# A change to a kernel

A Trainium2 kernel in raw Bass. Each change is traced through the code before it is run; then its result is given, and at the end why.

## The inputs

From the reference program:

~~~python
kernel_name = 'mk_xattn_ffn_d4_seqx_r4_8c924f'
~~~

The reference program's inputs, by name, type and shape:

~~~text
x: float32 [2, 1024, 256]
ctx_1024: float32 [2, 77, 256]
mask_BxS2_bf0: bool [2, 77]
mask_Bx1xSxS2_fk0: float32 [2, 1, 1024, 77]
L0_xattn_Wq: float32 [256, 256]
L0_xattn_bq: float32 [256]
L0_xattn_Wk: float32 [256, 256]
L0_xattn_bk: float32 [256]
L0_xattn_Wv: float32 [256, 256]
L0_xattn_bv: float32 [256]
L0_xattn_Wo: float32 [256, 256]
L0_xattn_bo: float32 [256]
L0_ffn_kernel: bfloat16 [256, 256]
L0_ffn_input_scale: float32 [1]
L0_ffn_kernel_scale: float32 [1]
L0_ffn_bias: bfloat16 [256]
L1_xattn_Wq: float32 [1024, 256]
L1_xattn_Wk: float32 [1024, 256]
L1_xattn_Wv: float32 [1024, 256]
L1_xattn_Wu: float32 [256, 1024]
L1_xattn_bu: float32 [256]
L1_xattn_qn_w: float32 [64]
L1_xattn_qn_b: float32 [64]
L1_xattn_kn_w: float32 [64]
L1_xattn_kn_b: float32 [64]
L1_ffn_router_w: float32 [8, 256]
L1_ffn_w1: float32 [8, 1024, 256]
L1_ffn_w2: float32 [8, 256, 1024]
L2_xattn_w1: float32 [256, 1024]
L2_xattn_b1: float32 [1024]
L2_xattn_w2: float32 [1024, 256]
L2_xattn_b2: float32 [256]
L2_xattn_g1: float32 [256]
L2_xattn_beta1: float32 [256]
L2_xattn_g2: float32 [256]
L2_xattn_beta2: float32 [256]
L2_xattn_g3: float32 [256]
L2_xattn_beta3: float32 [256]
L2_ffn_wg: float32 [256, 8]
L2_ffn_w1: float32 [8, 256, 512]
L2_ffn_w3: float32 [8, 256, 512]
L2_ffn_w2: float32 [8, 512, 256]
L3_xattn_Wq: float32 [256, 256]
L3_xattn_bq: float32 [256]
L3_xattn_Wk: float32 [256, 256]
L3_xattn_bk: float32 [256]
L3_xattn_Wv: float32 [256, 256]
L3_xattn_bv: float32 [256]
L3_xattn_Wo: float32 [256, 256]
L3_xattn_bo: float32 [256]
L3_ffn_clip_x: float32 [1]
L3_ffn_clip_down: float32 [1]
L3_ffn_w_gate: float32 [704, 256]
L3_ffn_w_up: float32 [704, 256]
L3_ffn_w_down: float32 [256, 704]
~~~

## The kernel

This version passes the check below. Parts that the changes do not touch are left out, as marked.

~~~python
from contextlib import ExitStack
import concourse.bass as bass
from concourse import mybir
F32 = mybir.dt.float32
F32R = mybir.dt.float32r
BF16 = mybir.dt.bfloat16
I32 = mybir.dt.int32
U8 = mybir.dt.uint8
ALU = mybir.AluOpType
ACT = mybir.ActivationFunctionType
AX = mybir.AxisListType
RMAX = bass.bass_isa.ReduceOp.max
P = 128
D = 256
KC = D // P
T = 2048
NT = T // P
# ... lines 18 to 20 left out
NG = NT // G
# ... lines 22 to 28 left out
EPS = 1e-5
E = 8
# ... lines 31 to 39 left out
    def __init__(self, nc, ctx, i):
        def sb(name, shape, dt=F32):
            return ctx.enter_context(nc.sbuf_tensor("ww_" + name, shape, dt))
        self.nc, self.i = nc, i
        sem = Semaphores(nc, ctx, "ww_")
        self.wq, self.wk, self.wv = (sb(n, [P, KC, WC * P]) for n in ("wq", "wk", "wv"))
        self.wq_hi, self.wq_lo = sb("wq_hi", [P, KC, WC * P], F32R), sb("wq_lo", [P, KC, WC * P], F32R)
        self.wo, self.cols, self.bo = sb("wo", [P, WC, D]), sb("cols", [P, 4]), sb("bo", [1, D])
        self.mean = sb("mean", [P, 2, KC, H])
        self.qk_loaded, self.rest_loaded, self.chain_sem = sem("qk_loaded"), sem("rest_loaded"), sem("chain")
        self.rest = 0
# ... lines 51 to 57 left out
        self.rest = 48
# ... lines 59 to 72 left out
        part = weights[step % 4 // 2][:, step % 2, :] if step < 4 else weights[(step - 1) % 4 // 2][:, (step - 1) % 2, :]
# ... lines 74 to 90 left out
    scale, width = WIDE ** -0.5, 2 * KEYS
    with ExitStack() as ctx:
        def sb(name, shape, dt=F32):
            return ctx.enter_context(nc.sbuf_tensor("L1_" + name, shape, dt))
        sem = Semaphores(nc, ctx, "L1_")
# ... lines 96 to 101 left out
        qnb, first = sb("qnb", [P, P]), sb("first", [1, P])
        krstd, ktmp, kvar = sb("krstd", [H, CK]), sb("ktmp", [H, CK]), sb("kvar", [H, CK])
        st, mv, pad = sb("st", [P, NT, 6]), sb("mv", [P, NT, 2]), sb("pad", [P, 1])
        var, rstd, tmp = sb("var", [P, NT]), sb("rstd", [P, NT]), sb("tmp", [P, NT])
# ... lines 106 to 110 left out
        mx, den = sb("mx", [P, 3, H]), sb("den", [P, 3, H])
# ... lines 112 to 114 left out
        ps = ctx.enter_context(nc.psum_tensor("L1_ps", [P, 8, BANK], F32))
# ... lines 116 to 118 left out
        cleared, value_psum, value_ready = sem("cleared"), sem("value_psum"), sem("value_ready")
# ... lines 120 to 124 left out
        exp_ready, recip_ready, probs_ready = sem("exp_ready"), sem("recip_ready"), sem("probs_ready")
# ... lines 126 to 143 left out
        place = {job: r for r, job in enumerate(ring)}
# ... lines 145 to 570 left out
    def __init__(self, tag, wq, wk, wv, wo, bo, bq, bk, bv, mask, mask_is_bool, beside=None):
        self.tag, self.wq, self.wk, self.wv, self.wo, self.bo = tag, wq, wk, wv, wo, bo
        self.bq, self.bk, self.bv = bq, bk, bv
        self.mask, self.mask_is_bool, self.beside = mask, mask_is_bool, beside
        self.scale = 16 ** -0.5
class Chain:
    def __init__(self, eng, sem, base=0, pad=None):
        self.eng, self.sem, self.base, self.pad, self.n = eng, sem, base, pad, 0
    def __call__(self, ins):
        ins.then_inc(self.sem, 1)
        self.n += 1
    def wait(self):
        if not isinstance(self.base, int) or self.base + self.n:
            self.eng.wait_ge(self.sem, self.base + self.n)
    def wait_apart(self):
        self.wait()
        self(self.eng.memset(self.pad, 0.0))
def spread(ap, axis, shape):
    return ap.unsqueeze(axis).broadcast_to(shape)
class Semaphores:
    def __init__(self, nc, ctx, tag):
        self.nc, self.tag, self.held = nc, tag, []
        ctx.callback(self.clear)
# ... lines 594 to 605 left out
def inverse_sqrt(nc, chain, v, r, t):
    chain(nc.vector.tensor_scalar(t.bitcast(I32), v.bitcast(I32), 1, None, ALU.logical_shift_right))
    chain.wait()
    chain(nc.vector.tensor_scalar(r.bitcast(I32), t.bitcast(I32), -1.0, float(0x5F3759DF), ALU.mult, ALU.add))
    for _ in range(3):
        chain.wait()
        chain(nc.vector.tensor_tensor(t, r, r, ALU.mult))
        chain.wait()
        chain(nc.vector.scalar_tensor_tensor(out=t, in0=t, scalar=-0.5, in1=v, op0=ALU.mult, op1=ALU.mult))
        chain.wait()
        chain(nc.vector.scalar_tensor_tensor(out=r, in0=t, scalar=1.5, in1=r, op0=ALU.add, op1=ALU.mult))
class Norm:
    STEPS = G + 3 + RSQRT_STEPS
    def __init__(self, nc, ctx, tag):
        def sb(name, shape):
            return ctx.enter_context(nc.sbuf_tensor(tag + name, shape, F32))
        self.nc = nc
        self.st, self.mv, self.pad = sb("st", [P, G, 6]), sb("mv", [P, G, 2]), sb("pad", [P, 1])
        self.var, self.rstd, self.tmp = sb("var", [P, G]), sb("rstd", [P, G]), sb("tmp", [P, G])
# ... lines 625 to 642 left out
    lo = c * width // P * P
# ... lines 644 to 657 left out
def fp8_product(nc, k, i):
    with ExitStack() as ctx:
        def sb(name, shape, dt=F32):
            return ctx.enter_context(nc.sbuf_tensor("f8_" + name, shape, dt))
        sem = Semaphores(nc, ctx, "f8_")
# ... lines 663 to 670 left out
        ident = sb("ident", [P, P], BF16)
        st, mv, pad = sb("st", [P, NT, 6]), sb("mv", [P, NT, 2]), sb("pad", [P, 1])
        var, rstd, tmp = sb("var", [P, NT]), sb("rstd", [P, NT]), sb("tmp", [P, NT])
# ... lines 674 to 811 left out
def route(nc, k, tag, hT, router, probs):
    with ExitStack() as ctx:
        def sb(name, shape, dt=F32):
            return ctx.enter_context(nc.sbuf_tensor(tag + name, shape, dt))
        sem = Semaphores(nc, ctx, tag)
# ... lines 817 to 820 left out
        den = sb("rden", [P, NT])
        ps_t = ctx.enter_context(nc.psum_tensor(tag + "ps_rt", [P, KC, GT], F32))
        ps_l = ctx.enter_context(nc.psum_tensor(tag + "ps_rl", [P, NT * E], F32))
# ... lines 824 to 826 left out
        hT_ready, hg_ready, hi_ready = sem("r_hT_ready"), sem("r_hg_ready"), sem("r_hi_ready")
        logits_group, logits_psum = sem("r_logits_group"), sem("r_logits_psum")
        max_ready, shifted, exp_ready, chain_sem = sem("r_max"), sem("r_shifted"), sem("r_exp"), sem("r_chain")
# ... lines 830 to 888 left out
ROWS = T + 2 * P
TILE = 2 * P
TILES = 2 * T // TILE + E - 1
SLOTS = 2 * TILES
LOADS = 2
def top2_experts(nc, k, i):
    with ExitStack() as ctx:
        def sb(name, shape, dt=F32):
            return ctx.enter_context(nc.sbuf_tensor("t2_" + name, shape, dt))
        sem = Semaphores(nc, ctx, "t2_")
        rows = nc.dram_tensor("t2_rows", (ROWS, D), F32, kind="Internal").ap()
        total = nc.dram_tensor("t2_total", (ROWS, D), F32, kind="Internal").ap()
        ps = ctx.enter_context(nc.psum_tensor("t2_ps", [P, 8, BANK], F32))
        experts = sb("experts", [P, TILES], I32)
        index = sb("index", [P, SLOTS], I32)
# ... lines 904 to 1097 left out
def dispatch_to_tiles(nc, k, i, ctx, sem, ps, rows, total, experts, index, slot_gate, experts_ready, index_ready,
                      rows_stored):
    def sb(name, shape, dt=F32):
        return ctx.enter_context(nc.sbuf_tensor("t2d_" + name, shape, dt))
    PAIRS = 2 * NT
# ... lines 1103 to 1105 left out
    probs = sb("probs", [P, NT, E])
    mx, den = sb("mx", [P, NT]), sb("den", [P, NT])
    st, mv = sb("st", [P, NT, 6]), sb("mv", [P, NT, 2])
    var, rstd, tmp, pad = sb("var", [P, NT]), sb("rstd", [P, NT]), sb("tmp", [P, NT]), sb("pad", [P, 1])
    empty = sb("empty", [P, 2, D])
    before8, before, ones = sb("before8", [P, E, E]), sb("before", [P, P]), sb("ones", [P, P], BF16)
    before_b = sb("before_b", [P, P], BF16)
    more, same = sb("more", [P, NT, E * E]), sb("same", [P, NT, E * E])
    rank, sel, picked = sb("rank", [P, NT * E]), sb("sel", [P, NT, E]), sb("picked", [P, (NT + 1) * E], BF16)
    lanes, places, tiles_i = sb("lanes", [P, P]), sb("places", [P, SLOTS]), sb("tiles_i", [P, TILES])
    token, spare = sb("token", [P, NT]), sb("spare", [P, SLOTS])
    count = sb("count", [P, E], I32)
    tiles, first, last = sb("tiles", [P, E]), sb("first", [P, E]), sb("last", [P, E])
    tri, past, expert = sb("tri", [P, E, E]), sb("past", [P, TILES, E]), sb("expert", [P, TILES])
    slot = sb("slot", [P, NT, E])
    pair, both = sb("pair", [P, 2, NT]), sb("both", [P, NT])
    own, gate = sb("own", [P, 2, NT, E]), sb("gate", [P, 2, NT])
    at, hi_i, lo_i = sb("at", [P, PAIRS], I32), sb("hi_i", [P, PAIRS], I32), sb("lo_i", [P, PAIRS], I32)
    hi, lo = sb("hi", [P, PAIRS]), sb("lo", [P, PAIRS])
# ... lines 1125 to 1127 left out
    loaded, h_ready, hT_psum, hT_ready = sem("d_loaded"), sem("d_h_ready"), sem("d_hT_psum"), sem("d_hT_ready")
    logits_psum, shifted, exp_ready = sem("d_logits"), sem("d_shifted"), sem("d_exp")
    iota_ready, cleared = sem("d_iota"), sem("d_cleared")
    picked_ready, order_psum = sem("d_picked"), sem("d_order")
    lane_ready, slots_psum = sem("d_lane"), sem("d_slots")
    chain_sem = sem("d_chain")
    PARTS = 4
    with nc.Block() as block:
        ps_l = ps[:, 4, 0:NT * E]
        ps_o = ps[:, 5, 0:(NT + 1) * E]
# ... lines 1138 to 1151 left out
        def _(pool):
# ... lines 1153 to 1161 left out
            nc.gpsimd.iota(spare[:], [[0, TILES], [P, 2]], base=T + 1, channel_multiplier=1,
                           allow_small_or_imprecise_dtypes=True).then_inc(iota_ready, 1)
        @block.scalar
        def _(act):
# ... lines 1166 to 1169 left out
            nc.scalar.activation(probs[:], probs[:], ACT.Exp).then_inc(exp_ready, 1)
        @block.tensor
        def _(pe):
            def turn(g):
                if g >= 2:
                    pe.wait_ge(hT_ready, g - 1)
# ... lines 1176 to 1184 left out
            for g in range(NG):
                if g + 1 < NG:
                    turn(g + 1)
                pe.wait_ge(hT_ready, g + 1)
# ... lines 1189 to 1207 left out
        def _(dve):
            chain = Chain(dve, chain_sem, 0, pad[:])
# ... lines 1210 to 1229 left out
            wide = [P, NT, E]
            chain(nc.vector.tensor_reduce(mx[:], logits, AX.X, ALU.max))
            chain.wait()
            nc.vector.tensor_tensor(probs[:], logits, spread(mx[:], 2, wide), ALU.subtract).then_inc(shifted, 1)
# ... lines 1234 to 1240 left out
            shape = [P, NT, E, E]
# ... lines 1242 to 1258 left out
            dve.wait_ge(iota_ready, 5)
# ... lines 1260 to 1278 left out
            nc.vector.tensor_scalar(experts[:], expert[:], float(E - 1), None, ALU.min).then_inc(experts_ready, 1)
# ... lines 1280 to 1290 left out
            four = [P, 2, NT, E]
# ... lines 1292 to 1312 left out
            part = PAIRS // PARTS
            for q in range(PARTS):
                ms = slice(q * part, (q + 1) * part)
                nc.vector.tensor_tensor(lane[:, ms, :], spread(lanes[:], 1, [P, part, P]), spread(lo[:, ms], 2, [P, part, P]),
                                        ALU.is_equal).then_inc(lane_ready, 1)
# ... lines 1318 to 1331 left out
BT = NT // B
# ... lines 1333 to 1339 left out
def transformer_block(nc, k, i):
    scale = float(D) ** -0.5
    with ExitStack() as ctx:
        def sb(name, shape, dt=F32):
            return ctx.enter_context(nc.sbuf_tensor("tb_" + name, shape, dt))
        sem = Semaphores(nc, ctx, "tb_")
# ... lines 1346 to 1350 left out
        after = sb("after", [P, P])
# ... lines 1352 to 1362 left out
        mx, nmx, den = sb("mx", [P, 2 * G]), sb("nmx", [P, 2 * G]), sb("den", [P, 2 * G])
        rden = sb("rden", [P, 2 * G])
        ps = ctx.enter_context(nc.psum_tensor("tb_ps", [P, 8, BANK], F32))
# ... lines 1366 to 1381 left out
        def place(q):
# ... lines 1383 to 1393 left out
        def _(pe):
# ... lines 1395 to 1398 left out
            done = {s_taken: 0, c_taken: 0, f_taken: 0}
# ... lines 1400 to 1411 left out
            def attend_self(q):
# ... lines 1413 to 1415 left out
                def scores(u):
# ... lines 1417 to 1420 left out
                    for lo in range(0, keys, BANK):
                        hi = min(keys, lo + BANK)
# ... lines 1423 to 1450 left out
            def turn(q, y, ready, psum_sem):
                pe.wait_ge(y0T_ready, len(normed))
                pe.wait_ge(ready, q + 1)
# ... lines 1454 to 1458 left out
            def attend_context(q):
# ... lines 1460 to 1468 left out
                for u in range(G):
# ... lines 1470 to 1472 left out
                    nc.tensor.transpose(ps[0:KEYS, 4 + u % 2, u // 2 * P:u // 2 * P + P],
                                        pc[:, u, :], k.ident[:]).then_inc(cT_psum, 1)
# ... lines 1475 to 1508 left out
        def _(act):
# ... lines 1510 to 1513 left out
            def attend_self(q):
                b, t0 = place(q)
                n0 = q * G
                def exp(u):
# ... lines 1518 to 1520 left out
                    nc.scalar.activation(p[:, u, 0:keys], src, ACT.Exp, bias=nmx[:, u:u + 1], scale=scale,
                                         accum_out=den[:, u:u + 1]).then_inc(s_exp, 1)
# ... lines 1523 to 1531 left out
            def attend_context(q):
# ... lines 1533 to 1535 left out
                for u in range(G):
                    act.wait_ge(c_max, n0 + u + 1)
                    nc.scalar.activation(pc[:, u, :], ps[:, u, 0:KEYS], ACT.Exp, bias=nmx[:, G + u:G + u + 1],
                                         scale=scale, accum_out=den[:, G + u:G + u + 1]).then_inc(c_exp, 1)
# ... lines 1540 to 1553 left out
        def _(pool):
            chain = Chain(pool, pool_chain)
            def scale_shift(q, y, normed, which, ready):
                own = y[:, q % B]
# ... lines 1558 to 1560 left out
                nc.gpsimd.tensor_tensor(own, own, spread(affine[:, which + 1, :], 1, [P, G, D]), ALU.add
                                        ).then_inc(ready, 1)
                pool.wait_ge(ready, q + 1)
# ... lines 1564 to 1571 left out
            def feed(q):
                b, t0 = place(q)
                scale_shift(q, y3, y3n_ready, 4, y3_ready)
                own = k.x[:, b * BT + t0:b * BT + t0 + G, :]
                nc.gpsimd.tensor_tensor(own, own, y3[:, b], ALU.add).then_inc(x_added, 1)
# ... lines 1577 to 1579 left out
        def _(dve):
# ... lines 1581 to 1585 left out
            def sums_free():
                for ready, groups in normed.items():
                    dve.wait_ge(ready, groups * G)
# ... lines 1589 to 1591 left out
            def attend_self(q):
                b, t0 = place(q)
                n0 = q * G
                def maximum(u):
# ... lines 1596 to 1598 left out
                    own = row[:, t * P:(t + 1) * P]
# ... lines 1600 to 1620 left out
            def attend_context(q):
# ... lines 1622 to 1630 left out
                for u in range(G):
                    c = G + u
                    dve.wait_ge(c_out, n0 + u + 1)
                    chain(nc.vector.reciprocal(rden[:, c:c + 1], den[:, c:c + 1]))
# ... lines 1635 to 1654 left out
CAPACITY = 1024
CHID = 512
CHC = CHID // P
BIT_PAIRS = 15
VALUES = 3
# ... lines 1660 to 1666 stand in the diff
    h = sb("h", [P, NT, D])
    hT = sb("hT", [P, 2, KC, GT])
    rw = sb("rw", [P, KC, E])
    probs = sb("probs", [P, NT, E])
    mx, den = sb("mx", [P, NT]), sb("den", [P, NT])
    st, mv = sb("st", [P, NT, 6]), sb("mv", [P, NT, 2])
# ... lines 1673 to 1713 stand in the diff
                act.wait_ge(hT_psum, g + 1)
                nc.scalar.copy(hT[:, g % 2], ps[:, 2 * (g % 2):2 * (g % 2) + 2, :]).then_inc(hT_ready, 1)
            act.wait_ge(shifted, 1)
            nc.scalar.activation(probs[:], probs[:], ACT.Exp).then_inc(exp_ready, 1)
        @block.tensor
        def _(pe):
            def turn(g):
                if g >= 2:
                    pe.wait_ge(hT_ready, g - 1)
                for u in range(G):
                    t = g * G + u
                    pe.wait_ge(h_ready, t + 1)
                    for kc in range(KC):
                        ins = nc.tensor.transpose(ps[:, 2 * (g % 2) + kc, u * P:(u + 1) * P],
                                                  h[:, t, kc * P:(kc + 1) * P], k.ident[:])
# ... lines 1729 to 1731 left out
            for g in range(NG):
                if g + 1 < NG:
                    turn(g + 1)
                pe.wait_ge(hT_ready, g + 1)
                for u in range(G):
                    t = g * G + u
                    for kc in range(KC):
# ... lines 1739 to 1747 stand in the diff
                    ins = nc.tensor.matmul(out[:, d * E:TE], ones_b[:], marks[:, 0:TE - d * E],
                                           start=False, stop=(d == NT - 1))
                ins.then_inc(done, 1)
            pe.wait_ge(marks_ready, 1)
            nc.tensor.matmul(ps_c[:, 0:E], ones[:], count[:], start=True, stop=True)
            earlier(ps_r, same_b, ranks_psum)
            pe.wait_ge(picked_ready, 1)
            earlier(ps_o, picked, order_psum)
# ... lines 1756 to 1772 stand in the diff
            dve.wait_ge(loaded, 32)
# ... lines 1774 to 1784 stand in the diff
            chain(nc.vector.tensor_reduce(mx[:], logits, AX.X, ALU.max))
            chain.wait()
            nc.vector.tensor_tensor(probs[:], logits, spread(mx[:], 2, wide), ALU.subtract).then_inc(shifted, 1)
            dve.wait_ge(exp_ready, 1)
            chain(nc.vector.tensor_reduce(den[:], probs[:], AX.X, ALU.add))
# ... lines 1790 to 1824 stand in the diff
            chain.wait()
# ... lines 1826 to 1833 stand in the diff
            chain.wait()
            chain(nc.vector.tensor_tensor(s2[:], rest[:], s1[:], ALU.subtract))
            dve.wait_ge(ranks_psum, 1)
            chain(nc.vector.tensor_scalar(need[:], ps_c[:, 0:E], -1.0, float(CAPACITY), ALU.mult, ALU.add))
            chain.wait()
            chain(nc.vector.tensor_tensor(rank[:], ps_r.rearrange("p (t e) -> p t e", e=E), spread(need[:], 1, wide),
                                          ALU.is_lt))
            chain.wait()
            chain(nc.vector.tensor_tensor(same[:], same[:], rank[:].rearrange("p t e -> p (t e)"), ALU.mult))
            chain.wait()
            chain(nc.vector.tensor_tensor(more[:], more[:], same[:], ALU.add))
            chain.wait()
# ... lines 1846 to 1874 stand in the diff
def choice_experts(nc, k, i):
    with ExitStack() as ctx:
        def sb(name, shape, dt=F32):
            return ctx.enter_context(nc.sbuf_tensor("ch_" + name, shape, dt))
        sem = Semaphores(nc, ctx, "ch_")
        rows = nc.dram_tensor("ch_rows", (T, D), F32, kind="Internal").ap()
        total = nc.dram_tensor("ch_total", (T, D), F32, kind="Internal").ap()
        ps = ctx.enter_context(nc.psum_tensor("ch_ps", [P, 8, BANK], F32))
        lo = sb("lo", [P, E, NT])
        place = sb("place", [P, NT, E, MARKS, CSLOTS], BF16)
        index, score = sb("index", [P, E, CSLOTS], I32), sb("score", [P, E, CSLOTS])
        lanes = sb("lanes", [P, P])
# ... lines 1887 to 1894 stand in the diff
        marks, number = sb("marks", [P, MARKS, CSLOTS]), sb("number", [P, CSLOTS])
        hg = sb("hg", [P, 3, G, D])
        hT_hi, hT_lo = sb("hT_hi", [P, 2, KC, GT], F32R), sb("hT_lo", [P, 2, KC, GT], F32R)
        silu, hid = sb("silu", [P, 2, GT]), sb("hid", [P, 2, GT])
# ... lines 1899 to 1907 left out
        w_hi_ready = [sem(f"w_hi_ready{m}") for m in range(3)]
        w_lo_ready = [sem(f"w_lo_ready{m}") for m in range(3)]
        lanes_ready, lane_ready, slots_psum, index_ready = sem("lanes"), sem("lane_ready"), sem("slots"), sem("index_ready")
# ... lines 1911 to 1914 left out
        gu_psum, silu_ready, hid_ready = sem("gu_psum"), sem("silu_ready"), sem("hid_ready")
        hid_hi_ready, hid_lo_ready = sem("hid_hi_ready"), sem("hid_lo_ready")
        y_psum, y_ready = sem("y_psum"), sem("y_ready")
        chain_sem = sem("chain")
# ... lines 1919 to 1930 stand in the diff
            sp.wait_ge(restored, 16)
        @block.gpsimd
        def _(pool):
            def at(s, u):
                return bass.IndirectOffsetOnAxis(ap=index[:, s // TURNS, s % TURNS * G + u:s % TURNS * G + u + 1], axis=0)
            def gather(s):
# ... lines 1937 to 1939 left out
                for u in range(G):
                    nc.gpsimd.indirect_dma_start(out=hg[:, s % 3, u, :], out_offset=None, in_=rows, in_offset=at(s, u)
                                                 ).then_inc(gathered[s % 3], 16)
            def add(s):
                for half in range(2):
# ... lines 1945 to 1948 left out
                    for u in (2 * half, 2 * half + 1):
                        nc.gpsimd.indirect_dma_start(out=total, out_offset=at(s, u), in_=y[:, s % 2, u, :], in_offset=None,
                                                     compute_op=ALU.add).then_inc(added[s % 2], 16)
            nc.gpsimd.iota(lanes[:], [[1, P]], base=0, channel_multiplier=0, allow_small_or_imprecise_dtypes=True
                           ).then_inc(lanes_ready, 1)
            pool.wait_ge(choice_stored, 32)
# ... lines 1955 to 1960 left out
                    add(s - 1)
            add(GROUPS - 1)
        @block.tensor
# ... lines 1964 to 1969 stand in the diff
                    ins = nc.tensor.matmul(ps_t(0)[:, 0:MARKS * CSLOTS], lane[:, e % 2, t, :],
                                           place[:, t, e].rearrange("p v s -> p (v s)"), start=(t == 0), stop=(t == NT - 1))
                ins.then_inc(slots_psum, 1)
            def turn(s):
# ... lines 1974 to 1977 left out
                for u in range(G):
                    for kc in range(KC):
                        ins = nc.tensor.transpose(ps_t(kc)[:, u * P:(u + 1) * P], hg[:, s % 3, u, kc * P:(kc + 1) * P],
                                                  k.ident[:])
                ins.then_inc(hT_psum, 1)
            def layer1(s):
                e, n = s // TURNS, s // TURNS % 2
                pe.wait_ge(hT_lo_ready, s + 1)
                for m in range(2):
                    pe.wait_ge(w_lo_ready[m], e + 1)
                for c in range(CHC):
# ... lines 1989 to 1991 left out
                    cs = slice(c * P, (c + 1) * P)
                    for m, out in enumerate(ps_gu(q)):
# ... lines 1994 to 1998 left out
            def layer2(s):
                e, n = s // TURNS, s // TURNS % 2
                pe.wait_ge(w_lo_ready[2], e + 1)
# ... lines 2002 to 2012 left out
            pe.wait_ge(value_ready, 1)
# ... lines 2014 to 2026 left out
        def _(act):
            def weight_hi(e, m):
                act.wait_ge(w_loaded[m], 16 * (e + 1))
# ... lines 2030 to 2034 left out
                nc.scalar.copy(w_hi[e % 2][m][:], w_in[m][:]).then_inc(w_hi_ready[m], 1)
# ... lines 2036 to 2040 left out
            def hid_round(q):
                act.wait_ge(hid_ready, q + 1)
                if q >= 2 * CHC:
# ... lines 2044 to 2051 stand in the diff
                    q = s * CHC + c
                    act.wait_ge(gu_psum, q + 1)
                    if q >= 2:
                        act.wait_ge(hid_ready, q - 1)
# ... lines 2056 to 2066 left out
        def _(dve):
            chain = Chain(dve, chain_sem)
            def one_hot(e):
                if e >= 2:
                    dve.wait_ge(slots_psum, e - 1)
                nc.vector.tensor_tensor(lane[:, e % 2], spread(lanes[:], 1, [P, NT, P]), spread(lo[:, e, :], 2, [P, NT, P]),
                                        ALU.is_equal).then_inc(lane_ready, 1)
            def table(e):
                dve.wait_ge(slots_psum, e + 1)
                chain(nc.vector.tensor_copy(marks[:].rearrange("p v s -> p (v s)"), ps_t(0)[:, 0:MARKS * CSLOTS]))
# ... lines 2077 to 2081 left out
                chain(nc.vector.tensor_tensor(score[:, e, :], score[:, e, :], marks[:, 2, :], ALU.add))
                chain(nc.vector.tensor_scalar(index[:, e, :], number[:], float(T - 1), None, ALU.min))
                chain.wait()
                dve.sem_inc(index_ready, 1)
            def routed(s):
                dve.wait_ge(gathered[s % 3], 16 * G * (s // 3 + 1))
                own = hg[:, s % 3]
                nc.vector.tensor_tensor(own, own, spread(score[:, s // TURNS, s % TURNS * G:(s % TURNS + 1) * G], 2,
# ... lines 2090 to 2094 left out
            def weight_lo(e, m):
                dve.wait_ge(w_hi_ready[m], e + 1)
                nc.vector.tensor_tensor(w_lo[e % 2][m][:], w_in[m][:], w_hi[e % 2][m][:].bitcast(F32), ALU.subtract
                                        ).then_inc(w_lo_ready[m], 1)
# ... lines 2099 to 2101 left out
                                        hid_hi[:, q // CHC % 2, q % CHC, :].bitcast(F32), ALU.subtract
                                        ).then_inc(hid_lo_ready, 1)
            def take_output(s, half):
                dve.wait_ge(y_psum, 2 * s + half + 1)
# ... lines 2106 to 2115 stand in the diff
            rows_lo(0)
            table(1)
            routed(1)
            for s in range(GROUPS):
# ... lines 2120 to 2147 left out
IC = -(-IH // P)
# ... lines 2149 to 2157 left out
def int8_feed_forward(nc, k, i):
    with ExitStack() as ctx:
        def sb(name, shape, dt=F32):
            return ctx.enter_context(nc.sbuf_tensor("q8_" + name, shape, dt))
# ... lines 2162 to 2180 left out
        sem = Semaphores(nc, ctx, "q8_")
# ... lines 2182 to 2185 left out
        y_psum, y_taken, chain_sem = sem("y_psum"), sem("y_taken"), sem("chain")
# ... lines 2187 to 2215 left out
        def _(act):
            with act.Fori(0, NG) as g:
                for c in range(IC):
                    act.wait_ge(g_psum, g * IC + c + 1)
                    act.wait_ge(hh_ready, 2 + g * IC + c - 1)
                    nc.scalar.activation(silu[:, c % 2, :], ps_g[:, c % 2, :], ACT.Silu,
                                         scale=w_scale[:, 0, c:c + 1]).then_inc(silu_ready, 1)
            act.wait_ge(inverse_ready, 1)
            for g in range(NG):
# ... lines 2225 to 2228 left out
                for c in range(IC):
# ... lines 2230 to 2233 left out
                    nc.scalar.activation(hq[:, g % 2, c, :], v, ACT.Copy, bias=-ROUNDER).then_inc(hq_ready, 1)
# ... lines 2235 to 2240 left out
        def _(dve):
            chain = Chain(dve, chain_sem)
# ... lines 2243 to 2246 left out
            with dve.Fori(0, NG) as g:
                loop = Chain(dve, chain_sem, chain.n + g * 2 * IC)
# ... lines 2249 to 2260 left out
            flat = peaks[:].rearrange("p m c g -> p m (c g)")
# ... lines 2262 to 2286 left out
def quantize_inputs(nc, k, i, wgT, wuT, wdT, w_scale, d_scale, d_row, clip, xqT, x_scale, x_inverse):
    with ExitStack() as ctx:
        def sb(name, shape, dt=F32):
            return ctx.enter_context(nc.sbuf_tensor("qi_" + name, shape, dt))
# ... lines 2291 to 2296 left out
        ident = sb("ident", [P, P], BF16)
# ... lines 2298 to 2300 left out
        ps_r = ctx.enter_context(nc.psum_tensor("qi_ps_r", [P, BANK], F32))
        norm = Norm(nc, ctx, "qi_")
        sem = Semaphores(nc, ctx, "qi_")
# ... lines 2304 to 2306 left out
        row_psum, chain_sem, cleared = sem("row_psum"), sem("chain"), sem("cleared")
# ... lines 2308 to 2335 left out
        def _(act):
# ... lines 2337 to 2348 left out
            nc.scalar.activation(hf, hf, ACT.Copy, scale=x_inverse[:, 0:1], bias=ROUNDER).then_inc(x_rounded, 1)
# ... lines 2350 to 2377 left out
        def _(dve):
            with dve.Fori(0, NG) as g:
                chain = Chain(dve, chain_sem, g * Norm.STEPS, norm.pad[:])
                norm(chain, lambda u: k.x[:, bass.ds(g * G + u, 1), :], lambda u: h[:, bass.ds(g * G + u, 1), :],
                     h_ready)
            chain = Chain(dve, chain_sem)
# ... lines 2384 to 2432 left out
BANDS = 4
HEAD = 17
def row_statistics(nc, chain, dve, x, tiles, st, mv, var, rstd, tmp):
    for t in tiles:
        chain(nc.vector.bn_stats(st[:, t, :], x[:, t, :]))
    chain.wait_apart()
    for t in tiles:
        ins = nc.vector.bn_aggr(mv[:, t, :], st[:, t, :])
    chain(ins)
    chain.wait()
    ts = slice(tiles[0], tiles[-1] + 1)
    chain(nc.vector.tensor_scalar(var[:, ts], mv[:, ts, 1], EPS, None, ALU.add))
    chain.wait()
    inverse_sqrt(nc, chain, var[:, ts], rstd[:, ts], tmp[:, ts])
    chain.wait()
def narrow_attention(nc, k, a):
    hd, width = 16, 8 * KEYS
    with ExitStack() as ctx:
        def sb(name, shape, dt=F32):
            return ctx.enter_context(nc.sbuf_tensor(a.tag + name, shape, dt))
        sem = Semaphores(nc, ctx, a.tag)
# ... lines 2454 to 2462 left out
        st, mv, pad = sb("st", [P, NT, 6]), sb("mv", [P, NT, 2]), sb("pad", [P, 1])
        var, rstd, tmp = sb("var", [P, NT]), sb("rstd", [P, NT]), sb("tmp", [P, NT])
# ... lines 2465 to 2473 left out
        ps = ctx.enter_context(nc.psum_tensor(a.tag + "ps", [P, 8, BANK], F32))
# ... lines 2475 to 2478 left out
        h_ready, hT_psum, hT_ready = sem("h_ready"), sem("hT_psum"), sem("hT_ready")
# ... lines 2480 to 2492 left out
        def ps_o():
# ... lines 2494 to 2517 left out
        def _(pe):
            def turn_rows(g):
                if g:
                    pe.wait_ge(hT_ready, g)
# ... lines 2522 to 2535 left out
            def queries(g):
                pe.wait_ge(hT_ready, g + 1)
# ... lines 2538 to 2562 left out
            def scores(n):
# ... lines 2564 to 2566 left out
                for c in range(HC16):
                    for j in range(BANDS):
                        ds = slice(j * P // BANDS, (j + 1) * P // BANDS)
                        at = (c * BANDS + j) * 2 * KEYS
# ... lines 2571 to 2574 left out
            def turn_probs(n, lo, hi):
                flat = s[:, n % G].rearrange("p h n -> p (h n)")
# ... lines 2577 to 2800 left out
def program(nc, i, out):
    k = Shared()
    with ExitStack() as ctx:
        def sb(name, shape, dt=F32):
            return ctx.enter_context(nc.sbuf_tensor(name, shape, dt))
        k.x = sb("x", [P, NT, D])
        k.ident = sb("ident", [P, P])
# ... lines 2808 to 2817 left out
        early = ctx.enter_context(ExitStack())
        wide = WideWeights(nc, early, i)
# ... lines 2820 to 2884 left out
~~~

## The check

Each version is built for the chip and then run in the instruction-level simulator with its race detector on. The run must end, and the outputs must be finite and agree with the reference within bounds. A version can fail by a data race, a semaphore race, a deadlock, NaN or inf, wrong values, a read of memory that it has not written, or a refusal by the build. The simulator fills memory that was never written with NaN and refuses most reads of bytes that still belong to an earlier tile. The race detector takes semaphore waits and drains, with what follows from them, as order. Queue order serves between TensorE's matmuls and transposes, except in the row-tile case below; on another engine it does not order a compute instruction's write after an earlier compute instruction's read, whatever the distance. It also counts as data races, when nothing orders them, two engines on one PSUM bank and 32-partition quadrant, reads included; two matmuls from different row tiles of one tiling mode into one bank and quadrant; and two Pool instructions in which different Q7 cores both read or both write the same 16 partitions, the cores being counted from each operand's start partition. A wait on an engine's compute instruction covers its earlier compute instructions. Most reads of SBUF or PSUM bytes last written under another tensor's name are refused, padding included.

## Change 1, to the kernel above

~~~diff
--- before.py
+++ after.py
@@ -1660,7 +1660,47 @@
 CSLOTS = CAPACITY // P
 MARKS = 5
 TURNS = 2
-def choose_tokens(nc, k, i, ctx, sem, ps, rows, total, lo, place, index, score, value_ready, choice_stored):
+class ChoiceMarks:
+    CUT = (0, 2, 8)
+    def __init__(self, nc, sb, sem, place):
+        self.nc, self.place = nc, place
+        self.hi, self.here = sb("hi", [P, NT, E]), sb("here", [P, NT, E, CSLOTS])
+        self.s0, self.s1, self.s2 = (sb(n, [P, NT * E], BF16) for n in ("s0", "s1", "s2"))
+        self.eighth, self.tile_no, self.lane_no = sb("eighth", [P, CSLOTS]), sb("tile_no", [P, NT]), sb("lane_no", [P, 1])
+        self.here_ready, self.scores_ready, self.lanes_ready = sem("here_ready"), sem("scores_ready"), sem("mark_lanes")
+    def iotas(self, done):
+        nc = self.nc
+        nc.gpsimd.iota(self.eighth[:], [[1, CSLOTS]], base=0, channel_multiplier=0, allow_small_or_imprecise_dtypes=True
+                       ).then_inc(done, 1)
+        nc.gpsimd.iota(self.tile_no[:], [[1, NT]], base=0, channel_multiplier=0, allow_small_or_imprecise_dtypes=True
+                       ).then_inc(done, 1)
+        nc.gpsimd.iota(self.lane_no[:], [[0, 1]], base=0, channel_multiplier=1, allow_small_or_imprecise_dtypes=True
+                       ).then_inc(done, 1)
+    def fill(self, dve, part):
+        nc, es = self.nc, slice(self.CUT[part], self.CUT[part + 1])
+        n = es.stop - es.start
+        shape = [P, NT, n, CSLOTS]
+        here = self.here[:, :, es, :]
+        nc.vector.tensor_tensor(here, spread(spread(self.eighth[:], 1, [P, n, CSLOTS]), 1, shape),
+                                spread(self.hi[:, :, es], 3, shape), ALU.is_equal).then_inc(self.here_ready, 1)
+        dve.wait_ge(self.here_ready, part + 1)
+        for m, s in enumerate((self.s0, self.s1, self.s2)):
+            nc.vector.tensor_tensor(self.place[:, :, es, m, :], here,
+                                    spread(s[:].rearrange("p (t e) -> p t e", e=E)[:, :, es], 3, shape), ALU.mult
+                                    ).then_inc(self.scores_ready, 1)
+        nc.vector.tensor_tensor(self.place[:, :, es, 3, :], here, spread(spread(self.tile_no[:], 2, [P, NT, n]), 3, shape),
+                                ALU.mult).then_inc(self.scores_ready, 1)
+    def lanes(self, act, part):
+        es = slice(self.CUT[part], self.CUT[part + 1])
+        act.wait_ge(self.here_ready, part + 1)
+        self.nc.scalar.activation(self.place[:, :, es, 4, :], self.here[:, :, es, :], ACT.Copy, scale=self.lane_no[:, 0:1]
+                                  ).then_inc(self.lanes_ready, 1)
+    def ready(self, pe, e):
+        part = 0 if e < self.CUT[1] else 1
+        pe.wait_ge(self.scores_ready, 4 * (part + 1))
+        pe.wait_ge(self.lanes_ready, part + 1)
+def choose_tokens(nc, k, i, ctx, sem, ps, rows, total, lo, place, index, score, value_ready, choice_stored, marks_of,
+                  first_loads):
     def sb(name, shape, dt=F32):
         return ctx.enter_context(nc.sbuf_tensor("ct_" + name, shape, dt))
     TE = NT * E
@@ -1673,41 +1713,39 @@
     var, rstd, tmp, pad = sb("var", [P, NT]), sb("rstd", [P, NT]), sb("tmp", [P, NT]), sb("pad", [P, 1])
     ones, before = sb("ones", [P, P]), sb("before", [P, P])
     ones_b, before_b = sb("ones_b", [P, P], BF16), sb("before_b", [P, P], BF16)
-    pair, bit_f, thr = sb("pair", [P, VALUES, E], I32), sb("bit_f", [P, 1]), sb("thr", [P, E], I32)
-    cand, kept = sb("cand", [P, VALUES, E], I32), sb("kept", [P, E], I32)
-    passed = sb("passed", [P, VALUES, E])
-    hit, counts = sb("hit", [P, VALUES, E, NT]), sb("counts", [P, VALUES * E])
+    lane_probs, hit = sb("lane_probs", [P, P]), sb("hit", [P, VALUES, P])
+    apart, own = sb("apart", [P, P], I32), sb("own", [P, P])
+    pair, cand, thr = sb("pair", [P, VALUES + 1], I32), sb("cand", [P, VALUES + 1]), sb("thr", [P, 1])
+    counts, passed, thr_wide = sb("counts", [P, VALUES + 1]), sb("passed", [P, VALUES + 1]), sb("thr_wide", [P, P])
     count, need = sb("count", [P, E]), sb("need", [P, E])
     same, same_b, more = sb("same", [P, TE]), sb("same_b", [P, TE], BF16), sb("more", [P, TE])
     rank, picked = sb("rank", [P, NT, E]), sb("picked", [P, TE], BF16)
-    slot, at, hi_i, lo_i = sb("slot", [P, TE]), sb("at", [P, TE], I32), sb("hi_i", [P, TE], I32), sb("lo_i", [P, TE], I32)
-    hi = sb("hi", [P, NT, E])
-    s0, s1, s2, rest = sb("s0", [P, TE], BF16), sb("s1", [P, TE], BF16), sb("s2", [P, TE], BF16), sb("rest", [P, TE])
-    eighth, tile_no, lane_no = sb("eighth", [P, CSLOTS]), sb("tile_no", [P, NT]), sb("lane_no", [P, 1])
-    here = sb("here", [P, NT, E, CSLOTS])
+    at, hi_i, lo_i = sb("at", [P, TE], I32), sb("hi_i", [P, TE], I32), sb("lo_i", [P, TE], I32)
+    beyond, rest = sb("beyond", [P, TE]), sb("rest", [P, TE])
+    hi, s0, s1, s2 = marks_of.hi, marks_of.s0, marks_of.s1, marks_of.s2
     loaded, h_ready, hT_psum, hT_ready = sem("c_loaded"), sem("c_h_ready"), sem("c_hT_psum"), sem("c_hT_ready")
     logits_psum, shifted, exp_ready = sem("c_logits"), sem("c_shifted"), sem("c_exp")
     count_ready, total_ready, marks_ready, ranks_psum = sem("c_count"), sem("c_total"), sem("c_marks"), sem("c_ranks")
+    probs_ready, turned_psum, thr_ready, limit_psum = sem("c_probs"), sem("c_turned"), sem("c_thr"), sem("c_limit")
     picked_ready, order_psum, iota_ready = sem("c_picked"), sem("c_order"), sem("c_iota")
     chain_sem = sem("c_chain")
     with nc.Block() as block:
-        ps_l, ps_c, ps_r, ps_o = ps[:, 4, 0:TE], ps[:, 5, 0:VALUES * E], ps[:, 6, 0:TE], ps[:, 7, 0:TE]
+        ps_l, ps_c, ps_r, ps_o = ps[:, 4, 0:TE], ps[:, 5, 0:E], ps[:, 6, 0:TE], ps[:, 7, 0:TE]
+        ps_p, ps_m = ps[:, 0, 0:P], ps[:, 1, 0:P]
         @block.sync
         def _(sp):
             sp.dma_start(rw[:], i["L2_ffn_wg"].rearrange("(c p) e -> p c e", p=P)).then_inc(loaded, 16)
             sp.dma_start(before[:], i["before128"]).then_inc(loaded, 16)
             sp.dma_start(total.rearrange("(t p) d -> p t d", p=P), k.x[:]).then_inc(choice_stored, 16)
+            first_loads(sp)
             sp.wait_ge(h_ready, NT)
             sp.dma_start(rows.rearrange("(t p) d -> p t d", p=P), h[:]).then_inc(choice_stored, 16)
             sp.wait_ge(choice_stored, 32)
         @block.gpsimd
         def _(pool):
-            nc.gpsimd.iota(eighth[:], [[1, CSLOTS]], base=0, channel_multiplier=0, allow_small_or_imprecise_dtypes=True
+            nc.gpsimd.iota(apart[:], [[E - 1, P]], base=0, channel_multiplier=1, allow_small_or_imprecise_dtypes=True
                            ).then_inc(iota_ready, 1)
-            nc.gpsimd.iota(tile_no[:], [[1, NT]], base=0, channel_multiplier=0, allow_small_or_imprecise_dtypes=True
-                           ).then_inc(iota_ready, 1)
-            nc.gpsimd.iota(lane_no[:], [[0, 1]], base=0, channel_multiplier=1, allow_small_or_imprecise_dtypes=True
-                           ).then_inc(iota_ready, 1)
+            marks_of.iotas(iota_ready)
         @block.scalar
         def _(act):
             for g in range(NG):
@@ -1739,9 +1777,14 @@
                         ins = nc.tensor.matmul(ps_l[:, t * E:(t + 1) * E], hT[:, g % 2, kc, u * P:(u + 1) * P],
                                                rw[:, kc, :], start=(kc == 0), stop=(kc == KC - 1))
             ins.then_inc(logits_psum, 1)
-            with pe.Fori(0, BIT_PAIRS) as step:
-                pe.wait_ge(count_ready, step + 1)
-                nc.tensor.matmul(ps_c, ones[:], counts[:], start=True, stop=True).then_inc(total_ready, 1)
+            pe.wait_ge(hT_ready, NG)
+            pe.wait_ge(probs_ready, 1)
+            nc.tensor.transpose(ps_p, probs[:].rearrange("p t e -> p (t e)"), k.ident[:]).then_inc(turned_psum, 1)
+            for step in range(BIT_PAIRS):
+                pe.wait_ge(count_ready, VALUES * (step + 1))
+                nc.tensor.matmul(ps_c[:, 0:VALUES + 1], own[:], counts[:], start=True, stop=True).then_inc(total_ready, 1)
+            pe.wait_ge(thr_ready, 1)
+            nc.tensor.transpose(ps_m, thr_wide[:], k.ident[:]).then_inc(limit_psum, 1)
             def earlier(out, marks, done):
                 nc.tensor.matmul(out, before_b[:], marks[:], start=True, stop=False)
                 for d in range(1, NT):
@@ -1756,17 +1799,7 @@
         @block.vector
         def _(dve):
             chain = Chain(dve, chain_sem, 0, pad[:])
-            for t in range(NT):
-                chain(nc.vector.bn_stats(st[:, t, :], k.x[:, t, :]))
-            chain.wait_apart()
-            for t in range(NT):
-                ins = nc.vector.bn_aggr(mv[:, t, :], st[:, t, :])
-            chain(ins)
-            chain.wait()
-            chain(nc.vector.tensor_scalar(var[:], mv[:, :, 1], EPS, None, ALU.add))
-            chain.wait()
-            inverse_sqrt(nc, chain, var[:], rstd[:], tmp[:])
-            chain.wait()
+            row_statistics(nc, chain, dve, k.x, range(NT), st, mv, var, rstd, tmp)
             for t in range(NT):
                 nc.vector.tensor_scalar(h[:, t, :], k.x[:, t, :], mv[:, t, 0:1], rstd[:, t:t + 1],
                                         ALU.subtract, ALU.mult).then_inc(h_ready, 1)
@@ -1774,11 +1807,15 @@
             chain(nc.vector.tensor_copy(before_b[:], before[:]))
             chain(nc.vector.memset(ones[:], 1.0))
             chain(nc.vector.memset(ones_b[:], 1.0))
+            dve.wait_ge(iota_ready, 1)
+            chain(nc.vector.tensor_scalar(apart[:], apart[:], E - 1, None, ALU.bitwise_and))
+            chain.wait()
+            chain(nc.vector.tensor_scalar(own[:], apart[:], 0, None, ALU.is_equal))
             low = 1 << (2 * BIT_PAIRS - 2)
-            for v in range(VALUES):
-                chain(nc.vector.memset(pair[:, v, :], (v + 1) * low))
-            chain(nc.vector.memset(bit_f[:], float(low)))
-            chain(nc.vector.memset(thr[:], 0))
+            for v in range(VALUES + 1):
+                chain(nc.vector.memset(pair[:, v:v + 1], v * low))
+            chain(nc.vector.memset(counts[:, 0:1], float(P)))
+            chain(nc.vector.memset(thr[:], 0.0))
             dve.wait_ge(logits_psum, 1)
             logits = ps_l.rearrange("p (t e) -> p t e", e=E)
             wide = [P, NT, E]
@@ -1790,35 +1827,29 @@
             chain.wait()
             chain(nc.vector.reciprocal(den[:], den[:]))
             chain.wait()
-            chain(nc.vector.tensor_tensor(probs[:], probs[:], spread(den[:], 2, wide), ALU.mult))
-            chain.wait()
-            by_expert = probs[:].rearrange("p t e -> p e t")
-            shape = [P, VALUES, E, NT]
-            first, per = chain.n, 6
-            with dve.Fori(0, BIT_PAIRS) as step:
-                loop = Chain(dve, chain_sem, first + step * per)
-                loop(nc.vector.tensor_tensor(cand[:], spread(thr[:], 1, [P, VALUES, E]), pair[:], ALU.bitwise_or))
-                loop.wait()
-                loop(nc.vector.tensor_tensor(hit[:], spread(by_expert, 1, shape), spread(cand[:].bitcast(F32), 3, shape),
-                                             ALU.is_ge))
-                loop.wait()
-                nc.vector.tensor_reduce(counts[:], hit[:].rearrange("p v e t -> p (v e) t"), AX.X, ALU.add
-                                        ).then_inc(count_ready, 1)
+            nc.vector.tensor_tensor(probs[:], probs[:], spread(den[:], 2, wide), ALU.mult).then_inc(probs_ready, 1)
+            dve.wait_ge(turned_psum, 1)
+            chain(nc.vector.tensor_copy(lane_probs[:], ps_p))
+            for step in range(BIT_PAIRS):
+                chain.wait()
+                chain(nc.vector.tensor_tensor(cand[:].bitcast(I32), thr[:].bitcast(I32).broadcast_to([P, VALUES + 1]),
+                                              pair[:], ALU.bitwise_or))
+                chain.wait()
+                for v in range(VALUES):
+                    nc.vector.tensor_scalar(hit[:, v, :], lane_probs[:], cand[:, v + 1:v + 2], None, ALU.is_ge, ALU.add,
+                                            accum_out=counts[:, v + 1:v + 2]).then_inc(count_ready, 1)
+                chain(nc.vector.tensor_scalar(pair[:], pair[:], 2, None, ALU.logical_shift_right))
                 dve.wait_ge(total_ready, step + 1)
-                loop(nc.vector.tensor_scalar(passed[:].rearrange("p v e -> p (v e)"), ps_c,
-                                             float(CAPACITY), bit_f[:, 0:1], ALU.is_ge, ALU.mult))
-                loop.wait()
-                with nc.allow_low_precision(reason="a sum below 2 ** 30 of few bits, exact in float32 and as an integer"):
-                    loop(nc.vector.tensor_reduce(kept[:], passed[:].rearrange("p v e -> p e v"), AX.X, ALU.add))
-                loop.wait()
-                loop(nc.vector.tensor_tensor(thr[:], thr[:], kept[:], ALU.bitwise_or))
-                nc.vector.tensor_scalar(pair[:], pair[:], 2, None, ALU.logical_shift_right)
-                loop(nc.vector.tensor_scalar(bit_f[:], bit_f[:], 0.25, None, ALU.mult))
-                loop.wait()
-                assert loop.n == per
-            chain.n += per * BIT_PAIRS
+                chain(nc.vector.scalar_tensor_tensor(out=passed[:], in0=ps_c[:, 0:VALUES + 1], scalar=float(CAPACITY),
+                                                     in1=cand[:], op0=ALU.is_ge, op1=ALU.mult))
+                chain.wait()
+                chain(nc.vector.tensor_reduce(thr[:], passed[:], AX.X, ALU.max))
+            chain.wait()
+            nc.vector.tensor_copy(thr_wide[:], thr[:].broadcast_to([P, P])).then_inc(thr_ready, 1)
             flat = probs[:].rearrange("p t e -> p (t e)")
-            limit = spread(thr[:].bitcast(F32), 1, wide)
+            limit = ps_m.rearrange("p (t e) -> p t e", e=E)
+            chain(nc.vector.tensor_copy(s0[:], flat))
+            dve.wait_ge(limit_psum, 1)
             chain(nc.vector.tensor_tensor(more[:].rearrange("p (t e) -> p t e", e=E), probs[:], limit, ALU.is_gt))
             chain(nc.vector.tensor_tensor(same[:].rearrange("p (t e) -> p t e", e=E), probs[:], limit, ALU.is_equal))
             chain(nc.vector.tensor_tensor(same_b[:].rearrange("p (t e) -> p t e", e=E), probs[:], limit, ALU.is_equal))
@@ -1826,8 +1857,6 @@
             chain(nc.vector.tensor_reduce(count[:], more[:].rearrange("p (t e) -> p e t", e=E), AX.X, ALU.add))
             chain.wait()
             dve.sem_inc(marks_ready, 1)
-            chain(nc.vector.tensor_copy(s0[:], flat))
-            chain.wait()
             chain(nc.vector.tensor_tensor(rest[:], flat, s0[:], ALU.subtract))
             chain.wait()
             chain(nc.vector.tensor_copy(s1[:], rest[:]))
@@ -1846,29 +1875,17 @@
             chain(nc.vector.tensor_copy(picked[:], more[:]))
             chain.wait()
             dve.sem_inc(picked_ready, 1)
+            chain(nc.vector.tensor_scalar(beyond[:], more[:], -float(2 * T), float(2 * T), ALU.mult, ALU.add))
+            chain.wait()
             dve.wait_ge(order_psum, 1)
-            chain(nc.vector.tensor_scalar(at[:], ps_o, 0.0, None, ALU.add))
+            chain(nc.vector.tensor_tensor(at[:], ps_o, beyond[:], ALU.add))
             chain.wait()
             chain(nc.vector.tensor_scalar(hi_i[:], at[:], 7, None, ALU.logical_shift_right))
             chain(nc.vector.tensor_scalar(lo_i[:], at[:], P - 1, None, ALU.bitwise_and))
             chain.wait()
             chain(nc.vector.tensor_copy(hi[:].rearrange("p t e -> p (t e)"), hi_i[:]))
             chain(nc.vector.tensor_copy(lo[:].rearrange("p e t -> p t e"), lo_i[:].rearrange("p (t e) -> p t e", e=E)))
-            dve.wait_ge(iota_ready, 3)
-            chain.wait()
-            four = [P, NT, E, CSLOTS]
-            chain(nc.vector.tensor_tensor(here[:], spread(spread(eighth[:], 1, [P, E, CSLOTS]), 1, four),
-                                          spread(hi[:], 3, four), ALU.is_equal))
-            chain.wait()
-            chain(nc.vector.tensor_tensor(here[:], here[:], spread(more[:].rearrange("p (t e) -> p t e", e=E), 3, four),
-                                          ALU.mult))
-            chain.wait()
-            for m, s in enumerate((s0, s1, s2)):
-                chain(nc.vector.tensor_tensor(place[:, :, :, m, :], here[:],
-                                              spread(s[:].rearrange("p (t e) -> p t e", e=E), 3, four), ALU.mult))
-            chain(nc.vector.tensor_tensor(place[:, :, :, 3, :], here[:],
-                                          spread(spread(tile_no[:], 2, [P, NT, E]), 3, four), ALU.mult))
-            chain(nc.vector.tensor_scalar(place[:, :, :, 4, :], here[:], lane_no[:, 0:1], None, ALU.mult))
+            dve.wait_ge(iota_ready, 4)
             chain.wait()
             dve.wait_ge(choice_stored, 32)
             dve.sem_inc(value_ready, 1)
@@ -1887,8 +1904,16 @@
         w_in = [sb(f"w_in{m}", shape) for m, shape in enumerate(([P, KC, CHID], [P, KC, CHID], [P, CHC, D]))]
         value_ready, choice_stored = sem("value_ready"), sem("choice_stored")
         w_loaded = [sem(f"w_loaded{m}") for m in range(3)]
+        marks_of = ChoiceMarks(nc, sb, sem, place)
+        def load_weights(sp, e):
+            for m, name in enumerate(("L2_ffn_w1", "L2_ffn_w3", "L2_ffn_w2")):
+                if e:
+                    sp.wait_ge(w_hi_ready[m], e)
+                    sp.wait_ge(w_lo_ready[m], e)
+                sp.dma_start(w_in[m][:], i[name][e].rearrange("(c p) j -> p c j", p=P)).then_inc(w_loaded[m], 16)
         with ExitStack() as early:
-            choose_tokens(nc, k, i, early, sem, ps, rows, total, lo, place, index, score, value_ready, choice_stored)
+            choose_tokens(nc, k, i, early, sem, ps, rows, total, lo, place, index, score, value_ready, choice_stored,
+                          marks_of, lambda sp: load_weights(sp, 0))
         w_hi, w_lo = [[[sb(f"w{m}_{part}{n}", w_in[m].shape, F32R) for m in range(3)] for n in range(2)]
                       for part in ("hi", "lo")]
         lane = sb("lane", [P, 2, NT, P], BF16)
@@ -1919,12 +1944,8 @@
         block = ctx.enter_context(nc.Block())
         @block.sync
         def _(sp):
-            for e in range(E):
-                for m, name in enumerate(("L2_ffn_w1", "L2_ffn_w3", "L2_ffn_w2")):
-                    if e:
-                        sp.wait_ge(w_hi_ready[m], e)
-                        sp.wait_ge(w_lo_ready[m], e)
-                    sp.dma_start(w_in[m][:], i[name][e].rearrange("(c p) j -> p c j", p=P)).then_inc(w_loaded[m], 16)
+            for e in range(1, E):
+                load_weights(sp, e)
             for n in range(2):
                 sp.wait_ge(added[n], 16 * G * (GROUPS // 2))
             sp.dma_start(k.x[:], total.rearrange("(t p) d -> p t d", p=P)).then_inc(restored, 16)
@@ -1964,6 +1985,7 @@
         def _(pe):
             def slots(e):
                 pe.wait_ge(lane_ready, e + 1)
+                marks_of.ready(pe, e)
                 if e:
                     pe.wait_ge(hT_lo_ready, TURNS * (e - 1) + 1)
                 for t in range(NT):
@@ -2044,8 +2066,10 @@
                     act.wait_ge(y_psum, 2 * (q // CHC - 1))
                 nc.scalar.copy(hid_hi[:, q // CHC % 2, q % CHC, :], hid[:, q % 2, :]).then_inc(hid_hi_ready, 1)
             act.wait_ge(value_ready, 1)
+            marks_of.lanes(act, 0)
             for m in range(3):
                 weight_hi(0, m)
+            marks_of.lanes(act, 1)
             rows_hi(0)
             for s in range(GROUPS):
                 for c in range(CHC):
@@ -2106,10 +2130,13 @@
                 if s >= 2:
                     dve.wait_ge(added[s % 2], 16 * G * (s // 2))
                 nc.vector.tensor_copy(y[:, s % 2, 2 * half:2 * half + 2, :], ps_y(half)).then_inc(y_ready, 1)
+            dve.wait_ge(value_ready, 1)
+            marks_of.fill(dve, 0)
             dve.wait_ge(lanes_ready, 1)
             one_hot(0)
             one_hot(1)
             table(0)
+            marks_of.fill(dve, 1)
             for m in range(3):
                 weight_lo(0, m)
             routed(0)
~~~

### Trace

1. The diff, hunk by hunk.
 - `ChoiceMarks`: `hi`, `here`, `s0..s2`, `eighth`, `tile_no`, `lane_no` under "ch_"; semaphores `here_ready`, `scores_ready`, `mark_lanes`; methods `iotas`, `fill`, `lanes`, `ready`.
 - Declarations in `choose_tokens`: new `lane_probs`, `hit`, `apart`, `own`, `pair`, `cand`, `counts`, `passed`, `thr_wide`, `beyond`; `ps_p` in bank 0, `ps_m` in bank 1, `ps_c` 8 wide in bank 5.
 - SP: `first_loads(sp)`. Pool: iota of `apart`, then three mark iotas.
 - PE: transpose of `probs`, 15 unrolled matmuls with `own`, transpose of `thr_wide`.
 - DVE: `row_statistics`, `own`, new search, `s0` moved, `beyond`, place filling removed.
 - `choice_experts`: `load_weights`, `marks_of`; SP loop from 1; `marks_of.ready` in `slots`; `lanes` on ACT; `fill` on DVE.

2. `own`. The iota gives apart[p,j] = p + 7j. With `bitwise_and` 7 it is (p - j) mod 8, zero exactly where the lanes share an expert. After the transpose, lane q = t*8+e, so 16 lanes share each expert. DVE waits `iota_ready` 1, the first Pool iota; the four increments all come from Pool in issue order, and the wait names only that iota's output. The AND and the compare have `chain.wait()` between them. `own` is symmetric, so its use as lhsT gives the group sum.

3. PSUM for the first transpose. Bank 0 was last read by ACT copying the last even group. PE has `pe.wait_ge(hT_ready, NG)` first, so no ACT read is open. `probs` is written with `probs_ready`, and PE waits for it. DVE waits `turned_psum` before reading `ps_p`. The next PE write goes to bank 5, and bank 0 is left alone. The transposed fp32 values come out uncast, as the Trainium skill's PSUM page says of transposes, so later equality tests against `probs` are sound.

4. Search arithmetic. `pair` starts as 0, 2^28, 2·2^28, 3·2^28, all exact in fp32. Step 0 gives cand = 0, 0x10000000, 0x20000000, 0x30000000. Shifts by 2 bring the unit to 2^14 at step 7 and to 1 at step 14. No candidate exceeds 0x3FFFFFFF, so none is NaN. Column 0 of `counts` is 128 and its group sum is 2048, at least 1024, so column 0 always passes and retains `thr`. `passed` is 1·cand or 0·cand, and the max picks the largest passing bit pattern, since nonnegative floats order as their bits. This equals the old greatest threshold with count at least CAPACITY. Are the counts legal? `tensor_scalar` with `accum_out` sums 128 zeros and ones in fp32; `op1` being ADD without a second scalar reads as the accumulator's operation. The Trainium skill says `tensor_scalar` has an accumulator form; the builder's argument convention is not printed.

5. Search semaphores. Step 0: three hits bring `count_ready` to 3; PE waits `VALUES * (step + 1)` = 3, then `total_ready` = 1; DVE waits 1. Step 7: 24 and 8. Step 14: 45 and 15. Can step 1's `counts` writes overtake the matmul's read? No, because DVE has passed `total_ready` 1. Can the step 1 matmul overwrite `ps_c` during the read into `passed`? PE needs `count_ready` 6, whose hits are issued after `chain.wait()` covers `passed`. The memset of `counts[:, 0:1]` and the write of `own` precede the hits on DVE, so the wait covers them.

6. Search hazards within DVE. `cand` is rewritten after `total_ready` (all hits done) and after the wait on `passed`. `pair` is shifted after the wait on its reader, and the next reader follows the step-opening `chain.wait()`, which also covers `thr`. `passed` is rewritten after the reduce that read it. `hit[:, v]` is rewritten after its older write was covered through PE. The three hits of one step write different slices and different `counts` columns. No same-engine pair is left open.

7. Threshold back. `thr_wide` [P,P] repeats each lane's value; its transpose gives column te the threshold of lane te on every partition, which is the `limit` layout. PE waits `thr_ready`, DVE waits `limit_psum`. Bank 1's last ACT read is covered by the same `hT_ready` wait. Each compare has one PSUM operand, `limit`, beside SBUF `probs`, as VectorE requires. The moved `s0` copy reads `probs`, completed per `turned_psum`; `rest` reads `s0` after the `chain.wait()` before `marks_ready`.

8. `beyond`. Does dropping the multiplication by `more` admit unpicked tokens? For picked tokens `beyond` is 0, at = 0..1023 and hi = 0..7. For unpicked ones at is at least 4096 and hi at least 32, equal to no `eighth`. `lo` for these is harmless, since every `place` value is then 0. `beyond` is waited on before `at`, and `more` was waited on before `picked_ready`. The suspicion closes on values.

9. Early weight load. `w_in` and `w_loaded` are made before `choose_tokens`, in the outer context. With e = 0 the closure never touches `w_hi_ready`, which is created later. `w_loaded[m]` gets 16 in the first block, and ACT in the second waits `16 * (e + 1)` = 16. The e = 1 load waits `w_hi_ready[m]` 1 and `w_lo_ready[m]` 1, both after data 0 was consumed, so two loads never share the semaphore in flight. No early tensor shares bytes with `w_in`, since it stays allocated. The other DMAs use `choice_stored`, both waited at 32.

10. `fill(dve, 0)`: CUT gives experts 0:2. `hi` was written in the previous block and waited by chain, and `iota_ready` 4 was waited before `value_ready`. `here_ready` 1 is waited before the products; `scores_ready` becomes 4. `fill(1)`: experts 2:8, `here_ready` 2, `scores_ready` 8. Patterns are partition plus three free dims, [P,16,n,8], as many as the removed code had. ACT writes mark 4 only; DVE writes marks 0..3; the 16-byte runs are disjoint. ACT reads `lane_no` after `here_ready`, which follows DVE's iota wait. The ACT scale is a [P,1] pointer in SBUF.

11. PE readiness. slots(0) needs `lane_ready` 1, `scores_ready` 4, `lanes_ready` 1. slots(1) is still part 0. slots(2) needs 8 and 2, covering the writes of experts 2:8. While PE reads expert 0 or 1, DVE and ACT write only experts 2 to 7, disjoint although interleaved under t. All five marks of each expert are written before its read.

12. Is there a cycle? ACT: `lanes(0)`, three weight copies, `lanes(1)` waiting `here_ready` 2. DVE: fill(0), one_hot twice, table(0) waiting slots(0), then fill(1), which needs nothing from ACT. ACT then passes `lanes(1)` and reaches rows_hi(0). DVE's `weight_lo(0, m)` waits `w_hi_ready`, placed before `lanes(1)` on ACT, and fill(1) comes before it on DVE, so both advance. slots(1) waits `hT_lo_ready` 1, given by rows_lo(0) before table(1), as printed. PE's call order is left out, but the added waits for slots(0) and slots(1) depend only on part 0, which needs nothing that comes after table(0)'s wait, and part 2's on work issued before rows_lo(0).

13. Correction of wording: the last item of step 12 means part 1, experts 2 to 7. Space: `ChoiceMarks` adds about 5.5 KiB to the outer scope; the full total cannot be formed from the printed lines, but the printed large tensors (x, place, w_in, w_hi and w_lo, hg, hT, hid pieces, lane) leave tens of KiB. `row_statistics` over range(NT) repeats the removed instructions, waits and `pad` write included.

14. Weighing. No fault was found. Riskiest accesses are the shared `place` tensor, closed by `pe.wait_ge(self.scores_ready, 4 * (part + 1))` with the `lanes_ready` wait, and the reused `counts`, closed by `dve.wait_ge(total_ready, step + 1)`. Remaining doubt lies in the `accum_out` form and unprinted lines. The forecast is that the version passes.

Verdict before the run: it passes the check (chance of passing: 83 in 100).

### Result

The version passed the check. It also gave the right result on a Trainium2 chip.

## Why change 1 passed

A near version failed with a data race:

~~~text
RaceCondition: Single-core race (core 0)
WRITE(ct_hit) without proper synchronization with prior op WRITE(ct_hit) which is DVE instruction #1523, but this WRITE is only synchronized with DVE instructions through #1522.
[cut]
~~~

From that version to this one:

~~~diff
--- before.py
+++ after.py
@@ -1714,5 +1714,5 @@
     ones, before = sb("ones", [P, P]), sb("before", [P, P])
     ones_b, before_b = sb("ones_b", [P, P], BF16), sb("before_b", [P, P], BF16)
-    lane_probs, hit = sb("lane_probs", [P, P]), sb("hit", [P, P])
+    lane_probs, hit = sb("lane_probs", [P, P]), sb("hit", [P, VALUES, P])
     apart, own = sb("apart", [P, P], I32), sb("own", [P, P])
     pair, cand, thr = sb("pair", [P, VALUES + 1], I32), sb("cand", [P, VALUES + 1]), sb("thr", [P, 1])
@@ -1837,5 +1837,5 @@
                 chain.wait()
                 for v in range(VALUES):
-                    nc.vector.tensor_scalar(hit[:], lane_probs[:], cand[:, v + 1:v + 2], None, ALU.is_ge, ALU.add,
+                    nc.vector.tensor_scalar(hit[:, v, :], lane_probs[:], cand[:, v + 1:v + 2], None, ALU.is_ge, ALU.add,
                                             accum_out=counts[:, v + 1:v + 2]).then_inc(count_ready, 1)
                 chain(nc.vector.tensor_scalar(pair[:], pair[:], 2, None, ALU.logical_shift_right))
~~~

The easiest place to break was the scratch output of the three counting instructions. Within one step the `for v in range(VALUES)` loop issues three `tensor_scalar` instructions with no wait between them. The line that keeps them apart is `nc.vector.tensor_scalar(hit[:, v, :], ...)`, with `hit` declared `[P, VALUES, P]`: each writes its own slice of `hit`, and its own column of `counts`.

The near version declared `hit` as `[P, P]` and wrote `hit[:]` three times. The message reports a WRITE of `ct_hit` against the earlier WRITE by DVE instruction #1523, with synchronization only through #1522. The second write is not named; it is likely the next `v` of the same step. Nothing reads `hit`, so the conflict is write against write in a discarded result.

The deciding rule comes from the message: DVE queue order alone does not order two overlapping writes.

Across steps the slices are reused safely by the code. PE waits `VALUES * (step + 1)` on `count_ready` before its matmul, and DVE waits `dve.wait_ge(total_ready, step + 1)`. So all three hits of a step are complete before the next step's hits: 3 at the first, 45 at the last.

The trace in hindsight. The forecast was right. Step 6 decided it: "The three hits of one step write different slices", with reuse across steps covered through PE.

Step 9 is false in "The other DMAs use `choice_stored`": the loads of `rw` and `before` increment `loaded`, which DVE awaits with `dve.wait_ge(loaded, 32)`; the two copies to `total` and `rows` use `choice_stored`.

The space margin in step 13 and the PE call order in step 12 rested on left-out lines; the build and the run settle both. The run also settles step 4's open doubt: `ALU.is_ge, ALU.add` with `accum_out` is accepted and gives the right counts.

To carry over. When a loop replaces one wide Vector instruction by several that have no wait between them, check that every output is distinct per trip, including a scratch output that nothing reads, and find the wait that covers its reuse on the next outer trip.
